# Start-up of the first token block: deferred transposes and the two-term split of the normalised tokens for the feed-forward

A Trainium2 kernel in Tile, reviewed for correctness before it was run.

## The reference

~~~python
import numpy as np
import jax
import jax.numpy as jnp
def _softmax(x, axis=-1):
    return jax.nn.softmax(x, axis=axis)
def _gelu(x):
    return jax.nn.gelu(x, approximate=True)
def _silu(x):
    return jax.nn.silu(x)
def _sigmoid(x):
    return jax.nn.sigmoid(x)
def _layernorm(x, axis=-1, eps=1e-05):
    m = jnp.mean(x, axis=axis, keepdims=True)
    v = jnp.var(x, axis=axis, keepdims=True)
    return (x - m) / jnp.sqrt(v + eps)
def _scatter_add(tgt, idx, src, axis=0):
    return tgt.at[idx].add(src)
def _segment_sum(src, seg, n):
    return jax.ops.segment_sum(src, seg, n)
kernel_name = 'mk_recurrent_d1_jaxref_r4_53a5fc'
def setup_inputs(seed: int=0):
    np.random.seed(seed)
    _w = jnp.asarray
    def _L0_attn_setup():
        import jax, jax.numpy as jnp
        import numpy as np
        B, S, HID = (2, 512, 512)
        H, D, K = (16, 128, 4)
        ROPE_BASE = 1000000.0
        EPS_NORM = 1e-06
        def _silu(u):
            return u * jax.nn.sigmoid(u)
        def _causal_dwconv(x_bsc, w_ck):
            C, Kw = w_ck.shape
            y = jax.lax.conv_general_dilated(x_bsc.transpose(0, 2, 1), w_ck[:, None, :], (1,), [(Kw - 1, 0)], dimension_numbers=('NCH', 'OIH', 'NCH'), feature_group_count=C)
            return y.transpose(0, 2, 1)
        def _lag(u, s):
            if s == 0:
                return u
            pad = [(0, 0), (s, 0)] + [(0, 0)] * (u.ndim - 2)
            return jnp.pad(u, pad)[:, :u.shape[1]]
        key = jax.random.key(seed)
        ks = jax.random.split(key, 12)
        p = lambda k, shape: jax.random.normal(k, shape, jnp.float32) * 0.02
        x = jax.random.normal(ks[0], (B, S, HID), jnp.float32)
        return {'x': x, 'Wq': p(ks[1], (HID, H * D)), 'Wk': p(ks[2], (HID, H * D)), 'Wv': p(ks[3], (HID, H * D)), 'Wz': p(ks[4], (HID, H * D)), 'Wa': p(ks[5], (HID, H)), 'Wb': p(ks[6], (HID, H)), 'conv_q_w': p(ks[7], (H * D, K)), 'conv_k_w': p(ks[8], (H * D, K)), 'conv_v_w': p(ks[9], (H * D, K)), 'norm_w': jnp.ones((H * D,), jnp.float32), 'Wout': p(ks[10], (H * D, HID))}
    _L0_attn_in = _L0_attn_setup()
    def _L0_ffn_setup():
        import jax, jax.numpy as jnp
        import numpy as np
        @jax.custom_vjp
        def ste_sign(x):
            return jnp.sign(x)
        def _ste_fwd(x):
            return (jnp.sign(x), None)
        def _ste_bwd(_, g):
            return (g,)
        ste_sign.defvjp(_ste_fwd, _ste_bwd)
        D_MODEL = 512
        D_HIDDEN = 2048
        key = jax.random.key(seed)
        k_x, k_up, k_dn = jax.random.split(key, 3)
        x = jax.random.normal(k_x, (2, 512, D_MODEL), dtype=jnp.float32)
        up_weight = jax.random.normal(k_up, (D_HIDDEN, D_MODEL), dtype=jnp.float32) * 0.02
        down_weight = jax.random.normal(k_dn, (D_MODEL, D_HIDDEN), dtype=jnp.float32) * 0.02
        up_scale = jnp.ones((D_HIDDEN,), dtype=jnp.float32)
        down_scale = jnp.ones((D_MODEL,), dtype=jnp.float32)
        output_scale = jnp.ones((1,), dtype=jnp.float32)
        return {'x': x, 'up_weight': up_weight, 'down_weight': down_weight, 'up_scale': up_scale, 'down_scale': down_scale, 'output_scale': output_scale}
    _L0_ffn_in = _L0_ffn_setup()
    _d = {'L0_attn_x': _L0_attn_in['x'], 'L0_attn_Wq': _L0_attn_in['Wq'], 'L0_attn_Wk': _L0_attn_in['Wk'], 'L0_attn_Wv': _L0_attn_in['Wv'], 'L0_attn_Wz': _L0_attn_in['Wz'], 'L0_attn_Wa': _L0_attn_in['Wa'], 'L0_attn_Wb': _L0_attn_in['Wb'], 'L0_attn_conv_q_w': _L0_attn_in['conv_q_w'], 'L0_attn_conv_k_w': _L0_attn_in['conv_k_w'], 'L0_attn_conv_v_w': _L0_attn_in['conv_v_w'], 'L0_attn_norm_w': _L0_attn_in['norm_w'], 'L0_attn_Wout': _L0_attn_in['Wout'], 'L0_ffn_up_weight': _L0_ffn_in['up_weight'], 'L0_ffn_down_weight': _L0_ffn_in['down_weight'], 'L0_ffn_up_scale': _L0_ffn_in['up_scale'], 'L0_ffn_down_scale': _L0_ffn_in['down_scale'], 'L0_ffn_output_scale': _L0_ffn_in['output_scale']}
    _x0 = _d['L0_attn_x']
    _d['L0_attn_x'] = jax.random.normal(jax.random.fold_in(jax.random.key(seed), 1), (1, 2048, 512), dtype=_x0.dtype)
    del _x0
    return _d
def reference(L0_attn_x, L0_attn_Wq, L0_attn_Wk, L0_attn_Wv, L0_attn_Wz, L0_attn_Wa, L0_attn_Wb, L0_attn_conv_q_w, L0_attn_conv_k_w, L0_attn_conv_v_w, L0_attn_norm_w, L0_attn_Wout, L0_ffn_up_weight, L0_ffn_down_weight, L0_ffn_up_scale, L0_ffn_down_scale, L0_ffn_output_scale):
    def _L0_attn_ref(x, Wq, Wk, Wv, Wz, Wa, Wb, conv_q_w, conv_k_w, conv_v_w, norm_w, Wout):
        import jax, jax.numpy as jnp
        import numpy as np
        B, S, HID = (2, 512, 512)
        H, D, K = (16, 128, 4)
        ROPE_BASE = 1000000.0
        EPS_NORM = 1e-06
        def _silu(u):
            return u * jax.nn.sigmoid(u)
        def _causal_dwconv(x_bsc, w_ck):
            C, Kw = w_ck.shape
            y = jax.lax.conv_general_dilated(x_bsc.transpose(0, 2, 1), w_ck[:, None, :], (1,), [(Kw - 1, 0)], dimension_numbers=('NCH', 'OIH', 'NCH'), feature_group_count=C)
            return y.transpose(0, 2, 1)
        def _lag(u, s):
            if s == 0:
                return u
            pad = [(0, 0), (s, 0)] + [(0, 0)] * (u.ndim - 2)
            return jnp.pad(u, pad)[:, :u.shape[1]]
        Bc, Sc, _ = x.shape
        q = _silu(x @ Wq)
        k = _silu(x @ Wk)
        v = _silu(x @ Wv)
        z = x @ Wz
        a = x @ Wa
        b = x @ Wb
        q = _causal_dwconv(q, conv_q_w)
        k = _causal_dwconv(k, conv_k_w)
        v = _causal_dwconv(v, conv_v_w)
        q = q.reshape(Bc, Sc, H, D)
        k = k.reshape(Bc, Sc, H, D)
        v = v.reshape(Bc, Sc, H, D)
        inv = 1.0 / ROPE_BASE ** (jnp.arange(0, D, 2, dtype=jnp.float32) / D)
        fr = jnp.arange(Sc, dtype=jnp.float32)[:, None] * inv[None, :]
        cos = jnp.concatenate([jnp.cos(fr), jnp.cos(fr)], -1)[None, :, None, :]
        sin = jnp.concatenate([jnp.sin(fr), jnp.sin(fr)], -1)[None, :, None, :]
        def rot_half(u):
            u1, u2 = jnp.split(u, 2, axis=-1)
            return jnp.concatenate([-u2, u1], axis=-1)
        q = q * cos + rot_half(q) * sin
        k = k * cos + rot_half(k) * sin
        q = q / jnp.maximum(jnp.linalg.norm(q, axis=-1, keepdims=True), 1e-12)
        k = k / jnp.maximum(jnp.linalg.norm(k, axis=-1, keepdims=True), 1e-12)
        scale = 1.0 / D ** 0.5
        out = jnp.zeros_like(v)
        for s in range(K):
            k_s = _lag(k, s)
            v_s = _lag(v, s)
            a_s = _lag(a, s)
            attn = jnp.einsum('bshd,bshd->bsh', q, k_s) * scale
            gate = jax.nn.sigmoid(a_s * b)
            out = out + (attn * gate)[..., None] * v_s
        out = out.reshape(Bc, Sc, H * D)
        rms = jax.lax.rsqrt(jnp.mean(out * out, axis=-1, keepdims=True) + EPS_NORM)
        out = out * rms * norm_w * _silu(z)
        return out @ Wout
    def _L0_ffn_ref(x, up_weight, down_weight, up_scale, down_scale, output_scale):
        import jax, jax.numpy as jnp
        import numpy as np
        @jax.custom_vjp
        def ste_sign(x):
            return jnp.sign(x)
        def _ste_fwd(x):
            return (jnp.sign(x), None)
        def _ste_bwd(_, g):
            return (g,)
        ste_sign.defvjp(_ste_fwd, _ste_bwd)
        D_MODEL = 512
        D_HIDDEN = 2048
        up_w = ste_sign(up_weight)
        down_w = ste_sign(down_weight)
        hidden = jnp.einsum('bsd,hd->bsh', x, up_w) * up_scale
        hidden = jax.nn.relu(hidden)
        out = jnp.einsum('bsh,dh->bsd', hidden, down_w) * down_scale
        return out * output_scale
    x = L0_attn_x
    xn = _layernorm(x, axis=-1)
    s = _L0_attn_ref(xn, L0_attn_Wq, L0_attn_Wk, L0_attn_Wv, L0_attn_Wz, L0_attn_Wa, L0_attn_Wb, L0_attn_conv_q_w, L0_attn_conv_k_w, L0_attn_conv_v_w, L0_attn_norm_w, L0_attn_Wout)
    g = _silu(_L0_ffn_ref(xn, L0_ffn_up_weight, L0_ffn_down_weight, L0_ffn_up_scale, L0_ffn_down_scale, L0_ffn_output_scale))
    x = x + s * g
    return x
_drawn_inputs = setup_inputs
def setup_inputs(seed=0):
    import zlib
    import numpy as np
    out = dict(_drawn_inputs(seed))
    spreads = {'L0_attn_norm_w': (1.0, 0.2),
     'L0_ffn_up_scale': (1.0, 0.2),
     'L0_ffn_down_scale': (1.0, 0.2)}
    factors = {}
    for name, (base, spread) in spreads.items():
        noise = np.random.default_rng([zlib.crc32(name.encode()), seed]).standard_normal(out[name].shape)
        drawn = base * np.exp(spread * noise) if base else spread * noise
        out[name] = jnp.asarray(drawn.astype(out[name].dtype))
    for name, factor in factors.items():
        out[name] = (out[name] * factor).astype(out[name].dtype)
    return out
~~~

## The kernel before

This version read memory that it had not written, or went out of bounds:

~~~text
RuntimeError: Attempt to read data for sbuf tensor xnT_58 (id: 6) accessed memory that's partially uninitialized
~~~

~~~python
from contextlib import ExitStack
import numpy as np
import concourse.bass as bass
import concourse.tile as tile
from concourse import mybir
from concourse._compat import with_exitstack
from concourse.masks import make_identity
F32 = mybir.dt.float32
F32R = mybir.dt.float32r
AF = mybir.ActivationFunctionType
ALU = mybir.AluOpType
PSUM = bass.MemoryType.PSUM
P = 128
S = 2048
HID = 512
H = 16
D = 128
LAGS = 4
HALO = LAGS - 1
CH = H * D
KC = HID // P
NP = H // 2
TB = 512
NTB = S // TB
TC = TB // P
NT = S // P
LW = P // LAGS
FF = 2048
NFC = FF // P
ROPE_BASE = 1000000.0
EPS_LN = 1e-5
EPS_RMS = 1e-6
NORM_MIN = 1e-12
class InOrder:
    def __init__(self, tc, engine):
        self.tc, self.engine = tc, engine
    def __getattr__(self, op):
        def run(*args, **kwargs):
            return self.tc.keep_in_program_order(getattr(self.engine, op)(*args, **kwargs))
        return run
@with_exitstack
def recurrent_layer(ctx: ExitStack, tc: tile.TileContext, a: dict, out: bass.AP):
    nc = tc.nc
    pe, dve = InOrder(tc, nc.tensor), InOrder(tc, nc.vector)
    pool = InOrder(tc, nc.gpsimd)
    act = InOrder(tc, nc.scalar)
    loads = {"by": nc.sync}
    const = ctx.enter_context(tc.tile_pool(name="const", bufs=1))
    xnT = const.tile([P, KC, HALO + S], F32, name="xnT")
    ss_acc = const.tile([P, NT], F32, name="ss_acc")
    ident = const.tile([P, P], F32, name="ident")
    of_head = const.tile([P, NP, LW], F32, name="of_head")
    turns = const.tile([P, 4], F32, name="turns")
    w_ab = const.tile([P, KC, LW], F32, name="w_ab")
    no_ab = const.tile([LW, HALO], F32, name="no_ab")
    of_heads = const.tile([P, NP // 2, LW], F32, name="of_heads")
    ones = const.tile([P, LW], F32, name="ones")
    eps_ln = const.tile([P, 1], F32, name="eps_ln")
    eps_rms = const.tile([P, 1], F32, name="eps_rms")
    conv_w = const.tile([P, 3, NP, 2, LAGS], F32, name="conv_w")
    norm_w = const.tile([P, NP, 2], F32, name="norm_w")
    up_scale = const.tile([P, NFC], F32, name="up_scale")
    kept = {n: const.tile([P, NP, 2, HALO], F32, name=f"kept_{n}") for n in ("rq", "rk", "rv", "k", "v")}
    kept_r = const.tile([LW, HALO], F32, name="kept_r")
    dram = ctx.enter_context(tc.tile_pool(name="dram", bufs=1, space=bass.MemoryType.DRAM))
    s_dram = dram.tile([S, HID], F32, name="s_dram")
    ln_dram = [dram.tile([2, TB], F32, name=f"ln_dram{b}") for b in range(NTB)]
    ab_dram = dram.tile([LW, HALO + S], F32, name="ab_dram")
    ss_dram = dram.tile([NTB, TB], F32, name="ss_dram")
    signs_dram = {n: dram.tile([P, NFC, HID], F32R, name=f"{n}_signs") for n in ("up", "down")}
    f_dram = dram.tile([TB, HID], F32, name="f_dram")
    co_dram = [dram.tile([LAGS, LW, TB], F32, name=f"co_dram{b}") for b in range(NTB)]
    att = ctx.enter_context(ExitStack())
    mm = att.enter_context(tc.tile_pool(name="mm", bufs=6, space=PSUM))
    sums = att.enter_context(tc.tile_pool(name="sums", bufs=1, space=PSUM))
    qk = att.enter_context(ExitStack())
    qks = qk.enter_context(tc.tile_pool(name="qks", bufs=1))
    make_identity(nc, ident)
    nc.vector.memset(ones, 1.0)
    nc.vector.memset(eps_ln, EPS_LN)
    nc.vector.memset(eps_rms, EPS_RMS)
    nc.vector.memset(xnT[:, :, 0:HALO], 0.0)
    for n in kept:
        nc.gpsimd.memset(kept[n], 0.0)
    nc.gpsimd.memset(kept_r, 0.0)
    nc.gpsimd.memset(no_ab, 0.0)
    def small_loads():
        nc.sync.dma_start(conv_w, a["conv_w"])
        nc.sync.dma_start(w_ab, a["w_ab"])
        nc.sync.dma_start(ab_dram[:, 0:HALO], no_ab)
        nc.sync.dma_start(turns, a["turns"])
        nc.sync.dma_start(of_head, a["of_head"])
        nc.sync.dma_start(of_heads, a["of_heads"])
        nc.sync.dma_start(norm_w, a["norm_w"])
        nc.sync.dma_start(up_scale, a["up_scale"])
    gates = {}
    def first_layer_norm():
        mv = qks.tile([P, TC, 2], F32, tag="mv", name="mv0", bufs=2)
        rstd = qks.tile([P, TC], F32, tag="rstd", name="rstd0", bufs=2)
        x_in = qks.tile([P, TC, HID], F32, tag="pr", name="x_in0", bufs=2)
        def measure(c):
            st = qks.tile([P, 6], F32, tag="st", name=f"st{c}", bufs=2)
            dve.bn_stats(st, x_in[:, c, :])
            dve.bn_aggr(mv[:, c, :], st)
            one = slice(c, c + 1)
            act.activation(rstd[:, one], mv[:, one, 1], AF.Sqrt, bias=eps_ln)
        def normalise(c):
            one = slice(c, c + 1)
            dve.reciprocal(rstd[:, one], rstd[:, one])
            dve.tensor_scalar(
                x_in[:, c, :], x_in[:, c, :], mv[:, c, 0:1], rstd[:, one], ALU.subtract, ALU.mult
            )
        def transpose(c):
            tp = mm.tile([P, KC, P], F32, tag="mm", name=f"tp{c}")
            for k in range(KC):
                pe.transpose(tp[:, k, :], x_in[:, c, k * P : (k + 1) * P], ident)
            act.copy(xnT[:, :, HALO + c * P : HALO + (c + 1) * P], tp)
        for c in range(TC):
            nc.sync.dma_start(x_in[:, c, :], a["x"][c * P : (c + 1) * P, :])
        for half in range(2):
            for c in range(2 * half, 2 * half + 2):
                measure(c)
            for c in range(2 * half, 2 * half + 2):
                normalise(c)
        transpose(0)
        idle_work(TB // 2)
        transpose(1)
        idle_work(TB // 2)
        def second_half():
            transpose(2)
            transpose(3)
        return second_half
    means = {}
    means = {}
    def statistics(b, c):
        if c == 0:
            means[b] = qks.tile([P, TC, 2], F32, tag="mv", name=f"mv{b}", bufs=2)
            nc.sync.dma_start(xnT[:, :, HALO + b * TB : HALO + (b + 1) * TB], a["xT"][b])
        t = b * TC + c
        x_in = qks.tile([P, HID], F32, tag="x_in", name=f"x_in{t}", bufs=1)
        nc.sync.dma_start(x_in, a["x"][t * P : (t + 1) * P, :])
        st = qks.tile([P, 6], F32, tag="st", name=f"st{t}", bufs=2)
        dve.bn_stats(st, x_in)
        dve.bn_aggr(means[b][:, c, :], st)
    def centre(b):
        mv = means.pop(b)
        ln = qks.tile([P, 2, TC], F32, tag="ln", name=f"ln{b}", bufs=2)
        nc.scalar.mul(ln[:, 0, :], mv[:, :, 0], -1.0)
        nc.scalar.activation(ln[:, 1, :], mv[:, :, 1], AF.Sqrt, bias=eps_ln)
        dve.reciprocal(ln[:, 1, :], ln[:, 1, :])
        for i in range(2):
            nc.sync.dma_start(ln_dram[b][i].rearrange("(c p) -> p c", p=P), ln[:, i, :])
        less = ln_dram[b][0:1].partition_broadcast(P)
        for k in range(KC):
            nc.gpsimd.dma_start(
                xnT[:, k : k + 1, HALO + b * TB : HALO + (b + 1) * TB], less, accum_op=ALU.add
            )
    def divide(b):
        rstd = qks.tile([P, TB], F32, tag="rq", name=f"rstd{b}", bufs=1)
        nc.sync.dma_start(rstd, ln_dram[b][1].partition_broadcast(P))
        at = xnT[:, :, HALO + b * TB : HALO + (b + 1) * TB]
        dve.tensor_tensor(at, at, rstd.unsqueeze(1).to_broadcast([P, KC, TB]), ALU.mult)
    def gate_products(b):
        chunks = mm.tile([P, TB], F32, tag="mm", name=f"ab{b}")
        for k in range(KC):
            pe.matmul(
                chunks[LW * k : LW * k + LW, :],
                w_ab[:, k, :],
                xnT[:, k, HALO + b * TB : HALO + (b + 1) * TB],
                start=True,
                stop=True,
                tile_position=(0, LW * k),
            )
        ab = qks.tile([P, TB], F32, tag="rk", name=f"ab_sb{b}", bufs=1)
        nc.scalar.copy(ab, chunks)
        to = ab_dram[:, HALO + b * TB : HALO + (b + 1) * TB]
        nc.gpsimd.dma_start(to, ab[0:LW, :])
        for k in range(1, KC):
            nc.gpsimd.dma_start(to, ab[LW * k : LW * k + LW, :], accum_op=ALU.add)
    def gate(b):
        g = qks.tile([P, TB], F32, tag="gate", name=f"gate{b}", bufs=1)
        other = qks.tile([P, TB], F32, tag="rk", name=f"gate_b{b}", bufs=1)
        for r in range(0, P, H):
            lo = HALO + b * TB - r // LW
            nc.sync.dma_start(g[r : r + H, :], ab_dram[0:H, lo : lo + TB])
            nc.sync.dma_start(other[r : r + H, :], ab_dram[H:, HALO + b * TB : HALO + (b + 1) * TB])
        dve.tensor_tensor(g, g, other, ALU.mult)
        nc.scalar.activation(g, g, AF.Sigmoid)
        gates[b] = g
    weights = {}
    def load(pool, n, p, b):
        w = pool.tile([P, KC, 2 * P], F32, tag="w", name=f"w{n}{p}_{b}", bufs=3)
        loads["by"].dma_start(w, a[f"w{n}"][p])
        weights[n] = w
    def with_halo(pool, name, tag, bufs, p, b):
        t = pool.tile([P, 2, HALO + TB], F32, tag=tag, name=f"{name}_{p}_{b}", bufs=bufs)
        nc.scalar.copy(t[:, :, 0:HALO], kept[name][:, p])
        return t
    def keep_halo(name, t, p, b):
        if b < NTB - 1:
            nc.scalar.copy(kept[name][:, p], t[:, :, TB : TB + HALO])
    def first_product(to, second_half):
        pps = [mm.tile([P, TB], F32, tag="mm", name=f"pq{j}_0_0") for j in range(2)]
        for lo in range(0, TB, TB // 2):
            for j in range(2):
                for k in range(KC):
                    pe.matmul(
                        pps[j][:, lo : lo + TB // 2],
                        weights["q"][:, k, j * P : (j + 1) * P],
                        xnT[:, k, HALO + lo : HALO + lo + TB // 2],
                        start=(k == 0),
                        stop=(k == KC - 1),
                    )
                if lo == j == 0:
                    second_half()
        for j in range(2):
            nc.scalar.activation(to[:, j, :], pps[j], AF.Silu)
    def project(n, p, b, to):
        if n == "q" and p == b == 0:
            first_product(to, second_half)
            return
        for j in range(2):
            pp = mm.tile([P, TB], F32, tag="mm", name=f"p{n}{j}_{p}_{b}")
            for k in range(KC):
                pe.matmul(
                    pp,
                    weights[n][:, k, j * P : (j + 1) * P],
                    xnT[:, k, HALO + b * TB : HALO + (b + 1) * TB],
                    start=(k == 0),
                    stop=(k == KC - 1),
                )
            nc.scalar.activation(to[:, j, :], pp, AF.Silu)
    def raw_of(pool, n, p, b, bufs=2):
        raw = with_halo(pool, f"r{n}", "raw", bufs, p, b)
        project(n, p, b, raw[:, :, HALO:])
        keep_halo(f"r{n}", raw, p, b)
        return raw
    def convolve(i, p, raw, to):
        for j in range(2):
            nc.scalar.mul(to[:, j, :], raw[:, j, HALO:], conv_w[:, i, p, j, LAGS - 1 : LAGS])
            for w in range(LAGS - 2, -1, -1):
                dve.scalar_tensor_tensor(
                    to[:, j, :],
                    raw[:, j, w : w + TB],
                    conv_w[:, i, p, j, w : w + 1],
                    to[:, j, :],
                    ALU.mult,
                    ALU.add,
                )
    banks = {}
    dots_due = []
    squares_due = []
    outputs_due = []
    def queries(p, b):
        if p or b:
            load(qks, "q", p, b)
        q = qks.tile([P, LAGS, 2, TB], F32, tag="q", name=f"q_{p}_{b}", bufs=1)
        q0 = q[:, LAGS - 1]
        convolve(0, p, raw_of(qks, "q", p, b), q0)
        return q
    def turn(q):
        q0, q1 = q[:, LAGS - 1], q[:, LAGS - 2]
        nc.scalar.mul(q1, q0, turns[:, 0:1])
        for j in range(2):
            dve.scalar_tensor_tensor(
                q1[:, j, :], q0[:, 1 - j, :], turns[:, 2 - j : 3 - j], q1[:, j, :], ALU.mult, ALU.add
            )
        for s in range(2, LAGS):
            at = LAGS - 1 - s
            dve.scalar_tensor_tensor(
                q[:, at], q[:, at + 1], turns[:, 3:4], q[:, at + 2], ALU.mult, ALU.subtract
            )
    def products(p, b, q, between=None, beside_k=None):
        n = f"_{p}_{b}"
        load(qks, "k", p, b)
        q0 = q[:, LAGS - 1]
        k = with_halo(qks, "k", "k", 1, p, b)
        raw = raw_of(qks, "k", p, b)
        if p % 2 == 0:
            sum_squares()
        convolve(1, p, raw, k[:, :, HALO:])
        keep_halo("k", k, p, b)
        if between:
            between()
        turn(q)
        if beside_k:
            beside_k()
        sq = [qks.tile([P, 2, TB], F32, tag=f"sq{j}", name=f"sq{j}" + n, bufs=2 - j) for j in range(2)]
        for j in range(2):
            nc.scalar.activation(sq[j][:, 0], q0[:, j], AF.Square)
            nc.scalar.activation(sq[j][:, 1], k[:, j, HALO:], AF.Square)
        nc.gpsimd.dma_start(sq[0], sq[1], accum_op=ALU.add)
        squares_due.append((p, sq[0]))
        def product(to, j, lo, hi):
            k0 = k[:, j, lo : lo + TB]
            k_lags = bass.AP(k0.tensor, k0.offset, [k0.ap[0], [1, hi - lo], k0.ap[1]])
            dve.tensor_tensor(to, q[:, lo:hi, j, :], k_lags, ALU.mult)
        pr = qks.tile([P, LAGS, TB], F32, tag="pr", name="pr0" + n, bufs=2)
        product(pr, 0, 0, LAGS)
        if not b or p % 2 == 0:
            pr1 = qks.tile([P, LAGS, TB], F32, tag="pr", name="pr1" + n, bufs=2)
            product(pr1, 1, 0, LAGS)
            if b:
                nc.gpsimd.dma_start(pr, pr1, accum_op=ALU.add)
            elif p < NP - 1:
                dve.tensor_tensor(pr, pr, pr1, ALU.add)
        else:
            product(q[:, :, 1], 1, 0, LAGS)
            if p == 1:
                nc.gpsimd.dma_start(pr, q[:, :, 1], accum_op=ALU.add)
            else:
                dve.tensor_tensor(pr, pr, q[:, :, 1], ALU.add)
        if not b:
            prs = [pr, pr1] if p == NP - 1 else [pr]
            dots_due.append([p, prs, of_head[:, p], p == NP - 1, True])
            return
        for h in range(0, P, D // 2):
            first, second = slice(h, h + D // 4), slice(h + D // 4, h + D // 2)
            if p % 2 == 0:
                nc.gpsimd.dma_start(pr[first], pr[second], accum_op=ALU.add)
            else:
                both = dots_due[-1][1][0]
                nc.gpsimd.dma_start(both[second], pr[first])
                nc.gpsimd.dma_start(both[second], pr[second], accum_op=ALU.add)
        if p % 2 == 0:
            dots_due.append([p, [pr], of_heads[:, p // 2], p == NP - 2, False])
        else:
            dots_due[-1][-1] = True
    def add(to, s, heads, src, start, stop):
        rows = to[LW * s : LW * s + LW, :]
        pe.matmul(rows, heads, src, start=start, stop=stop, tile_position=(0, LW * s))
    def sum_squares():
        if not squares_due:
            return
        if squares_due[0][0] == 0:
            banks["squares"] = sums.tile([P, TB], F32, tag="squares", name="squares")
        for p, sq in squares_due:
            for i in (1, 0):
                add(banks["squares"], 2 * (p % 2) + 1 - i, of_head[:, p], sq[:, i, :], p < 2, p >= NP - 2)
        squares_due.clear()
    def sum_dots():
        p, prs, heads, last, _ = dots_due.pop(0)
        if p == 0:
            banks["dots"] = sums.tile([P, TB], F32, tag="dots", name="dots")
        for pr in prs:
            for s in range(LAGS):
                src = pr[:, LAGS - 1 - s, :]
                add(banks["dots"], s, heads, src, p == 0, last and pr is prs[-1])
    def sums_of_o(b):
        so = mm.tile([P, TB], F32, tag="mm", name=f"so{b}")
        for j in range(2):
            add(so, j, ones, squares[b][:, j], True, True)
        row = vs.tile([P, HID], F32, tag="part", name=f"so_sb{b}", bufs=3)
        nc.scalar.copy(row[0 : 2 * LW], so[0 : 2 * LW])
        nc.gpsimd.dma_start(ss_dram[b : b + 1], row[0:1])
        nc.gpsimd.dma_start(ss_dram[b : b + 1], row[LW : LW + 1], accum_op=ALU.add)
    squares = {}
    rows = {}
    def norms(b):
        sqs = banks["squares"]
        r = qks.tile([P, HALO + TB], F32, tag="r", name=f"r{b}", bufs=1)[0 : 2 * LW]
        nc.scalar.copy(r[0:LW, 0:HALO], kept_r)
        sq2 = qks.tile([P, TB], F32, tag="rk", name=f"sq2{b}", bufs=1)[0 : 2 * LW]
        nc.scalar.copy(sq2, sqs[2 * LW :, :])
        norm = r[:, HALO:]
        dve.tensor_tensor(norm, sq2, sqs[0 : 2 * LW, :], ALU.add)
        dve.tensor_scalar_max(norm, norm, NORM_MIN * NORM_MIN)
        nc.scalar.activation(norm, norm, AF.Sqrt)
        rows[b] = r
    def norms_in_rows(b):
        r = rows[b]
        dve.reciprocal(r[:, HALO:], r[:, HALO:])
        if b < NTB - 1:
            nc.scalar.copy(kept_r, r[0:LW, TB : TB + HALO])
        rk = qks.tile([P, TB], F32, tag="rk", name=f"rk{b}", bufs=1)
        rq = qks.tile([P, TB], F32, tag="rq", name=f"rq{b}", bufs=1)
        for s in range(LAGS):
            at = slice(LW * s, LW * s + LW)
            nc.sync.dma_start(rq[at, :], r[LW :, HALO:])
            nc.sync.dma_start(rk[at, :], r[0:LW, HALO - s : HALO - s + TB])
        rows[b] = rk, rq
    def coefficients(b):
        dots = banks["dots"]
        rk, rq = rows.pop(b)
        dve.tensor_tensor(rq, rq, gates.pop(b), ALU.mult)
        dve.scalar_tensor_tensor(rk, dots, 1.0 / D**0.5, rk, ALU.mult, ALU.mult)
        dve.tensor_tensor(rk, rk, rq, ALU.mult)
        nc.sync.dma_start(co_dram[b].rearrange("s r t -> (s r) t"), rk)
    gated = {}
    def values(p, b, raw):
        v = with_halo(vs, "v", "v", 1, p, b)
        convolve(2, p, raw, v[:, :, HALO:])
        keep_halo("v", v, p, b)
        return v
    def load_wo(p, b):
        wo = vs.tile([P, 2, HID], F32, tag="wo", name=f"wo_{p}_{b}", bufs=3)
        loads["by"].dma_start(wo, a["wo"][p])
        return wo
    def gates_of_output(p, b):
        z = vs.tile([P, 2, TB], F32, tag="z", name=f"z_{p}_{b}", bufs=1)
        project("z", p, b, z)
        return z
    def weighted(p, b, v):
        n = f"_{p}_{b}"
        o = vs.tile([P, 2, TB], F32, tag="o", name="o" + n, bufs=1)
        for s in range(LAGS):
            if s % 2 == 0:
                bc = vs.tile([P, 2, TB], F32, tag="bc", name=f"bc{s}" + n, bufs=3)
                for h in range(2):
                    row = co_dram[b][s : s + 2, 2 * p + h, :]
                    loads["by"].dma_start(
                        bc[h * D // 2 : (h + 1) * D // 2], row.partition_broadcast(D // 2)
                    )
            b2 = bc[:, s % 2].unsqueeze(1).to_broadcast([P, 2, TB])
            v_s = v[:, :, HALO - s : HALO - s + TB]
            if s == 0:
                dve.tensor_tensor(o, v_s, b2, ALU.mult)
            else:
                te = vs.tile([P, 2, TB], F32, tag="te", name=f"te{s}" + n, bufs=2)
                dve.tensor_tensor(te, v_s, b2, ALU.mult)
                dve.tensor_tensor(o, o, te, ALU.add)
        if p == 0:
            squares[b] = vs.tile([P, 2, TB], F32, tag="ss", name=f"ss{b}", bufs=1)
            nc.scalar.activation(squares[b], o, AF.Square)
        else:
            o2 = vs.tile([P, 2, TB], F32, tag="o2", name="o2" + n, bufs=1)
            nc.scalar.activation(o2, o, AF.Square)
            pool.dma_start(squares[b], o2, accum_op=ALU.add)
        return o
    def gated_output(p, b, o, z, wo):
        oz = vs.tile([P, 2, TB], F32, tag="oz", name=f"oz_{p}_{b}", bufs=3)
        for j in range(2):
            dve.scalar_tensor_tensor(
                oz[:, j, :], o[:, j, :], norm_w[:, p, j : j + 1], z[:, j, :], ALU.mult, ALU.mult
            )
        gated[p] = oz, wo
        if p % 2 == 1:
            pairs = gated.pop(p - 1), gated.pop(p)
            outputs_due.append(lambda midway: output_projection(p, b, midway, *pairs))
        if p == NP - 1:
            outputs_due.append(lambda midway: sums_of_o(b))
    def output_projection(p, b, midway, *pairs):
        for c in range(TC):
            if midway and c == TC // 2:
                midway()
            po = mm.tile([P, HID], F32, tag="mm", name=f"po{c}_{p}_{b}")
            for i, (of, w) in enumerate(pairs):
                for j in range(2):
                    pe.matmul(
                        po,
                        of[:, j, c * P : (c + 1) * P],
                        w[:, j, :],
                        start=(i == 0 and j == 0),
                        stop=(i == 1 and j == 1),
                    )
            part = vs.tile([P, HID], F32, tag="part", name=f"part{c}_{p}_{b}", bufs=3)
            nc.scalar.copy(part, po)
            t = b * TC + c
            rows = s_dram[t * P : (t + 1) * P, :]
            if p == 1:
                nc.gpsimd.dma_start(rows, part)
            else:
                nc.gpsimd.dma_start(rows, part, accum_op=ALU.add)
    def output_projections(midway=None):
        if midway and not outputs_due:
            midway()
        while outputs_due:
            outputs_due.pop(0)(midway)
            midway = None
    first_due = []
    def step(p, b, beside_q=None, beside_k=None):
        at = b >= 0
        change = p == 0 and at
        q = queries(p, b + 1)
        if beside_q:
            beside_q()
        if change and b:
            sum_squares()
            norms(b)
        due = bool(dots_due) and dots_due[0][-1]
        if change and not b:
            def beside_k():
                norms(b)
                norms_in_rows(b)
        products(p, b + 1, q, (lambda: norms_in_rows(b)) if change and b else None, beside_k)
        if p == NP - 1 and b + 2 < NTB:
            gate_products(b + 2)
        if at:
            load(vs, "v", p, b)
            raw = raw_of(vs, "v", p, b, 1)
        if first_due:
            first_due.pop()()
        if at:
            v = values(p, b, raw)
        midway = sum_dots if due else None
        late = at and p == 2
        if not late:
            output_projections(midway)
        if change:
            coefficients(b)
        if at:
            load(vs, "z", p, b)
            wo = load_wo(p, b)
            z = gates_of_output(p, b)
            if late:
                output_projections(midway)
            out_of = lambda: gated_output(p, b, weighted(p, b, v), z, wo)
            if change:
                first_due.append(out_of)
            else:
                out_of()
        if p == 1 and at:
            gate(b + 1)
        if b + 2 < NTB:
            if p < TC:
                statistics(b + 2, p)
            if p == TC - 1:
                centre(b + 2)
            elif p == 5:
                divide(b + 2)
    still = qks.tile([P, 2, HALO + TB], F32, tag="raw", name="still", bufs=2)
    nc.vector.memset(still[:, 0, :], 0.0)
    unread = mm.tile([P, TB], F32, tag="mm", name="unread")
    def idle_work(n):
        pe.matmul(unread[:, 0:n], still[:, 0, 0:P], still[:, 0, 0:n], start=True, stop=True)
    for n in (TB, TB, TB // 2):
        idle_work(n)
    second_half = first_layer_norm()
    load(qks, "q", 0, 0)
    small_loads()
    def in_two_terms(pool, x, tag, bufs, shape, name):
        hi = pool.tile(shape, F32R, tag=f"{tag}_hi", name=f"{name}_hi", bufs=bufs)
        lo = pool.tile(shape, F32R, tag=f"{tag}_lo", name=f"{name}_lo", bufs=bufs)
        dve.tensor_copy(hi, x)
        dve.tensor_tensor(lo, x, hi, ALU.subtract)
        return hi, lo
    def tokens(b):
        return xnT[:, :, HALO + b * TB : HALO + (b + 1) * TB]
    def up_projection(ph, pool, f, b, up_f, xs):
        for k in range(KC):
            for i, term in enumerate(xs):
                pe.matmul(
                    ph,
                    up_f[:, k, :],
                    term[:, k, :],
                    start=(k == 0 and i == 0),
                    stop=(k == KC - 1 and i == 1),
                )
        hid = pool.tile([P, TB], F32, tag="hid", name=f"hid{f}_{b}", bufs=3)
        nc.scalar.activation(hid, ph, AF.Relu, scale=up_scale[:, f : f + 1])
        return in_two_terms(pool, hid, "hid", 5, [P, TB], f"hid{f}_{b}")
    G = 4
    with tc.tile_pool(name="pre", bufs=1, side="right") as pre:
        signs = {}
        def fetch(g, which):
            for f in range(G * g, G * g + G):
                raw = pre.tile([P, HID], F32, tag="raw", name=f"pre_{which}_raw{f}", bufs=4)
                src = a[which][f]
                nc.sync.dma_start(raw, src.rearrange("p k m -> p (k m)") if which == "up" else src)
                sign = pre.tile([P, HID], F32R, tag="sign", name=f"pre_{which}{f}", bufs=8)
                nc.scalar.activation(sign, raw, AF.Sign)
                nc.gpsimd.dma_start(signs_dram[which][:, f], sign)
                signs[which, f] = sign
        hids = {}
        def ups(lo, hi):
            for f in range(lo, hi):
                up_f = signs.pop(("up", f)).rearrange("p (k m) -> p k m", k=KC)
                ph = mm.tile([P, TB], F32, tag="mm", name=f"ph{f}")
                hids[f] = up_projection(ph, pre, f, 0, up_f, xs)
        def downs(g, lo, hi):
            for c in range(lo, hi):
                pf = mm.tile([P, HID], F32, tag="mm", name=f"pf{g}_{c}")
                for f in range(G * g, G * g + G):
                    for i, term in enumerate(hids[f]):
                        pe.matmul(
                            pf,
                            term[:, c * P : (c + 1) * P],
                            signs["down", f],
                            start=(f == G * g and i == 0),
                            stop=(f == G * g + G - 1 and i == 1),
                        )
                part = pre.tile([P, HID], F32, tag="part", name=f"f{g}_{c}", bufs=3)
                nc.scalar.copy(part, pf)
                to = f_dram[c * P : (c + 1) * P, :]
                if g == 0:
                    nc.gpsimd.dma_start(to, part)
                else:
                    nc.gpsimd.dma_start(to, part, accum_op=ALU.add)
        xs = in_two_terms(pre, tokens(0), "xs", 1, [P, KC, TB], "xs0")
        for p in range(NP):
            g = p // 2
            if p == 0:
                def first_ups():
                    fetch(0, "up")
                    ups(0, G)
                step(p, -1, None, first_ups)
            elif p % 2 == 0:
                step(p, -1, lambda: ups(G * g, G * g + 2), lambda: ups(G * g + 2, G * g + G))
            else:
                step(p, -1, lambda: downs(g, 0, 2), lambda: downs(g, 2, TC))
            if p < NP - 1:
                fetch((p + 1) // 2, "down" if p % 2 == 0 else "up")
            if p == 0:
                gate_products(0)
            elif p == 2:
                gate(0)
    vs = att.enter_context(tc.tile_pool(name="vs", bufs=1, side="right"))
    for b in range(NTB - 1):
        for p in range(NP):
            step(p, b)
    last = NTB - 1
    loads["by"] = InOrder(tc, nc.sync)
    load(vs, "v", 0, last)
    raw = raw_of(vs, "v", 0, last, 1)
    load(vs, "v", 1, last)
    load(vs, "z", 0, last)
    sum_squares()
    norms(last)
    norms_in_rows(last)
    v = values(0, last, raw)
    raw = raw_of(vs, "v", 1, last, 1)
    load(vs, "v", 2, last)
    wo = load_wo(0, last)
    z_weights = {0: weights["z"]}
    load(vs, "z", 1, last)
    z_weights[1] = weights["z"]
    sum_dots()
    coefficients(last)
    output_projections()
    qk.close()
    ffw = ctx.enter_context(tc.tile_pool(name="ffw", bufs=1))
    up = ffw.tile([P, NFC, HID], F32R, name="up")
    NFD = 4
    first_down = ffw.tile([P, NFD, HID], F32R, name="first_down")
    down_scale = ffw.tile([P, HID], F32, name="down_scale")
    out_scale = ffw.tile([P, 1], F32, name="out_scale")
    rms = ffw.tile([P, NT], F32, name="rms")
    def ups_ahead(f, ph):
        hids.append((1, f, up_projection(ph, ffw, f, 1, up_of(f), xs)))
    def up_of(f):
        return up[:, f].rearrange("p (k m) -> p k m", k=KC)
    v_weights = {}
    for p in range(NP + 1):
        if 1 < p < NP:
            weights["v"] = v_weights.pop(p)
            raw = raw_of(vs, "v", p, last, 1)
        if p:
            weights["z"] = z_weights.pop(p - 1)
            z = gates_of_output(p - 1, last)
        if p % 2 == 1:
            output_projections()
        if 1 < p < NP:
            load(vs, "z", p, last)
            z_weights[p] = weights["z"]
        if 0 < p < NP:
            v = values(p, last, raw)
        if p and p + 2 < NP:
            load(vs, "v", p + 2, last)
        if p + 2 < NP:
            v_weights[p + 2] = weights["v"]
        if p:
            gated_output(p - 1, last, o, z, wo)
        if p < NP:
            o = weighted(p, last, v)
        if 0 < p < NP:
            wo = load_wo(p, last)
        if p < NP:
            some = slice(2 * p, 2 * p + 2)
            pool.dma_start(up[:, some], signs_dram["up"][:, some])
        else:
            pool.dma_start(first_down, signs_dram["down"][:, 0:NFD])
        if p == 4:
            xs = in_two_terms(ffw, tokens(1), "xs", 1, [P, KC, TB], "xs1")
    hids = []
    for f in range(2):
        ups_ahead(f, mm.tile([P, TB], F32, tag="mm", name=f"ph{f}_1"))
    output_projections()
    nc.sync.dma_start(down_scale, a["down_scale"].partition_broadcast(P))
    nc.sync.dma_start(out_scale, a["out_scale"].partition_broadcast(P))
    nc.sync.dma_start(ss_acc, ss_dram.rearrange("b (c p) -> p (b c)", p=P))
    nc.scalar.activation(rms, ss_acc, AF.Sqrt, bias=eps_rms, scale=1.0 / CH)
    dve.reciprocal(rms, rms)
    att.close()
    with tc.tile_pool(name="ff", bufs=1, side="right") as ff, tc.tile_pool(
        name="ph", bufs=3, space=PSUM
    ) as phs, tc.tile_pool(name="pf", bufs=1, space=PSUM) as pfs:
        down = ff.tile([P, NFC - NFD, HID], F32R, name="down")
        for f in range(NFD, NFC, G):
            nc.gpsimd.dma_start(down[:, f - NFD : f - NFD + G], signs_dram["down"][:, f : f + G])
        def ends(b, banks=None):
            loaded = []
            for c in range(TC):
                t = b * TC + c
                rows = slice(t * P, (t + 1) * P)
                x = ff.tile([P, HID], F32, tag="x", name=f"x{t}", bufs=4)
                nc.sync.dma_start(x, a["x"][rows, :])
                y = ff.tile([P, HID], F32, tag="y", name=f"y{t}", bufs=4)
                nc.sync.dma_start(y, s_dram[rows, :])
                g = ff.tile([P, HID], F32, tag="g", name=f"g{t}", bufs=4)
                if not banks:
                    nc.sync.dma_start(g, f_dram[rows, :])
                loaded.append((rows, x, y, g))
            def scale(c):
                g = loaded[c][-1]
                dve.scalar_tensor_tensor(
                    g, banks[c] if banks else g, out_scale, down_scale, ALU.mult, ALU.mult
                )
            def silu(c):
                g = loaded[c][-1]
                nc.scalar.activation(g, g, AF.Silu)
            def by_y(c):
                _, _, y, g = loaded[c]
                t = b * TC + c
                dve.scalar_tensor_tensor(g, y, rms[:, t : t + 1], g, ALU.mult, ALU.mult)
            def plus_x(c):
                rows, x, _, g = loaded[c]
                dve.tensor_tensor(g, g, x, ALU.add)
                nc.sync.dma_start(out[rows, :], g)
            def gate(c):
                silu(c)
                by_y(c)
                plus_x(c)
            if b == last:
                return scale, silu, by_y, plus_x
            return scale, gate
        def down_projection(c, f, terms):
            for i, term in enumerate(terms):
                pe.matmul(
                    pf[c],
                    term[:, c * P : (c + 1) * P],
                    first_down[:, f] if f < NFD else down[:, f - NFD],
                    start=(f == 0 and i == 0),
                    stop=(f == NFC - 1 and i == 1),
                )
        for b in range(1, NTB):
            pf = [pfs.tile([P, HID], F32, name=f"pf{c}") for c in range(TC)]
            for f in range(2, NFC + 2):
                ub, uf = (b, f) if f < NFC else (b + 1, f - NFC)
                if uf == 0 and ub < NTB:
                    xs = ahead
                if ub < NTB:
                    ph = phs.tile([P, TB], F32, name="ph")
                    hids.append((ub, uf, up_projection(ph, ffw, uf, ub, up_of(uf), xs)))
                if b == 1 and f == 2:
                    scale, gate = ends(0)
                if b == 1 and f in (6, 8, 10, 12):
                    scale(f // 2 - 3)
                    gate(f // 2 - 3)
                if b > 1 and f < 2 + TC:
                    gate(f - 2)
                if f == NFC - 4 and b + 1 < NTB:
                    ahead = in_two_terms(
                        ff if b == 1 else ffw, tokens(b + 1), "xs", 1, [P, KC, TB], f"xs{b + 1}"
                    )
                if b == last and f >= NFC - 3:
                    continue
                _, df, terms = hids.pop(0)
                for c in range(TC):
                    down_projection(c, df, terms)
            if b == last:
                scale, silu, by_y, plus_x = ends(b, pf)
                n = len(hids)
                def downs(c, lo, hi):
                    for _, df, terms in hids[lo:hi]:
                        down_projection(c, df, terms)
                    if hi == n:
                        scale(c)
                        silu(c)
                downs(0, 0, n - 1)
                downs(1, 0, 2)
                downs(0, n - 1, n)
                downs(1, 2, n)
                by_y(0)
                plus_x(0)
                by_y(1)
                downs(2, 0, n)
                plus_x(1)
                by_y(2)
                downs(3, 0, n)
                plus_x(2)
                by_y(3)
                plus_x(3)
            else:
                scale, gate = ends(b, pf)
                for c in range(TC):
                    scale(c)
def _by_pairs(w):
    w = w.reshape(*w.shape[:-1], NP, 2, 2, D // 2)
    return np.swapaxes(w, -2, -3).reshape(*w.shape[:-4], NP, 2, P)
def _laid_out(i):
    a = {"x": i["L0_attn_x"].reshape(S, HID)}
    a["xT"] = a["x"].reshape(NTB, TB, KC, P).transpose(0, 3, 2, 1)
    for n in "qkvz":
        w = _by_pairs(i[f"L0_attn_W{n}"].reshape(KC, P, CH))
        a[f"w{n}"] = w.transpose(2, 1, 0, 3, 4).reshape(NP, P, KC, 2 * P)
    a["wo"] = _by_pairs(i["L0_attn_Wout"].T).transpose(1, 3, 2, 0)
    w_ab = np.concatenate([i[f"L0_attn_W{n}"] for n in "ab"], axis=1)
    a["w_ab"] = w_ab.reshape(KC, P, LW).transpose(1, 0, 2)
    conv = [_by_pairs(i[f"L0_attn_conv_{n}_w"].T) for n in "qkv"]
    a["conv_w"] = np.stack(conv).transpose(4, 0, 2, 3, 1)
    a["norm_w"] = _by_pairs(i["L0_attn_norm_w"]).transpose(2, 0, 1)
    a["up"] = i["L0_ffn_up_weight"].reshape(NFC, P, KC, P).transpose(0, 3, 2, 1)
    a["down"] = i["L0_ffn_down_weight"].T.reshape(NFC, P, HID)
    a["up_scale"] = i["L0_ffn_up_scale"].reshape(NFC, P).T
    a["down_scale"] = i["L0_ffn_down_scale"]
    a["out_scale"] = i["L0_ffn_output_scale"]
    return a
def _constants():
    f = np.float32
    inv = f(1.0) / f(ROPE_BASE) ** (np.arange(0, D, 2, dtype=f) / f(D))
    turn = np.tile(inv.astype(np.float64), 2)
    turns = np.stack([np.cos(turn), np.sin(turn), -np.sin(turn), 2 * np.cos(turn)], axis=1)
    row = np.arange(LW) % H
    half = np.arange(P) // 64
    of_head = (row[None, None, :] == 2 * np.arange(NP)[None, :, None] + half[:, None, None])
    second = np.arange(P) % 64 // 32
    head = 4 * np.arange(NP // 2)[None, :] + (2 * second + half)[:, None]
    of_heads = row[None, None, :] == head[:, :, None]
    return {
        "of_heads": of_heads.astype(f),
        "turns": turns.astype(f),
        "of_head": of_head.astype(f),
    }
def kernel(**inputs):
    import concourse.bacc as bacc
    from concourse.bass_utils import run_bass_kernel_spmd
    inputs = {n: np.asarray(v) for n, v in inputs.items()}
    laid = {**_laid_out(inputs), **_constants()}
    nc = bacc.Bacc("TRN2", target_bir_lowering=False, num_devices=1)
    arrays, args = {}, {}
    for n, v in laid.items():
        v = np.ascontiguousarray(v)
        arrays[f"in_{n}_dram"] = v
        args[n] = nc.dram_tensor(
            f"in_{n}_dram", v.shape, mybir.dt.from_np(v.dtype), kind="ExternalInput"
        ).ap()
    out = nc.dram_tensor("out_0_dram", (S, HID), F32, kind="ExternalOutput").ap()
    with tile.TileContext(nc) as tc:
        recurrent_layer(tc, args, out)
    r = run_bass_kernel_spmd(nc, [arrays], core_ids=[0])
    return r.results[0]["out_0_dram"].reshape(1, S, HID)
~~~

## The change

The opening overlaps the layer norm and transposes of the first 512 tokens with the first query product, so chunks 2 and 3 are transposed between that product's matmuls. The feed-forward needs the whole normalised block as a high and a low F32R term, `xs`. The change makes that split part of the deferred work: `second_half` first runs the remaining transposes, then builds `xs`. `ups` finds `xs` through the closure when the first up-projections are issued.

~~~diff
--- before.py
+++ after.py
@@ -125,12 +125,9 @@
         transpose(0)
         idle_work(TB // 2)
         transpose(1)
         idle_work(TB // 2)
-        def second_half():
-            transpose(2)
-            transpose(3)
-        return second_half
+        return lambda: (transpose(2), transpose(3))
     means = {}
     means = {}
     def statistics(b, c):
         if c == 0:
@@ -524,9 +521,9 @@
     def idle_work(n):
         pe.matmul(unread[:, 0:n], still[:, 0, 0:P], still[:, 0, 0:n], start=True, stop=True)
     for n in (TB, TB, TB // 2):
         idle_work(n)
-    second_half = first_layer_norm()
+    other_chunks = first_layer_norm()
     load(qks, "q", 0, 0)
     small_loads()
     def in_two_terms(pool, x, tag, bufs, shape, name):
         hi = pool.tile(shape, F32R, tag=f"{tag}_hi", name=f"{name}_hi", bufs=bufs)
@@ -585,9 +582,13 @@
                 if g == 0:
                     nc.gpsimd.dma_start(to, part)
                 else:
                     nc.gpsimd.dma_start(to, part, accum_op=ALU.add)
-        xs = in_two_terms(pre, tokens(0), "xs", 1, [P, KC, TB], "xs0")
+        xs = None
+        def second_half():
+            nonlocal xs
+            other_chunks()
+            xs = in_two_terms(pre, tokens(0), "xs", 1, [P, KC, TB], "xs0")
         for p in range(NP):
             g = p // 2
             if p == 0:
                 def first_ups():
~~~

## The check

The check is the build for the chip, then a run in the instruction-level simulator with its race detector on. The run must end, and the outputs must be finite and agree with the reference within bounds. The ways it can end:

A. it passes
B. a data race: two accesses to the same memory (SBUF, PSUM or DRAM) that nothing orders, a PSUM bank conflict among them
C. a semaphore race: a wait that different increments can meet, or an increment or clear that is not ordered with a wait and can change what the wait sees
D. deadlock or hang: instructions wait on each other for ever, whether the build finds the cycle, the simulator stops, or the run times out
E. NaN or inf turns up in an output or on the way
F. wrong values: finite, but they differ from the reference by more than the check allows
G. a read of memory that was never written or still holds another tile's data, or an access out of bounds
H. the build refuses the kernel: no space, an operand or instruction that the hardware rules do not allow, or a check of the builder such as low-precision accumulation
I. the chip stops the program with an error

## The review, before the run

**Initialisation of `xnT`, the earlier failure.** The split reads `tokens(0)`, columns 3 to 514 of `xnT`.
- `first_layer_norm` itself runs only `transpose(0)` and `transpose(1)`, which fill columns 3 to 258.
- The rest comes from `return lambda: (transpose(2), transpose(3))`.
- The new `second_half` calls `other_chunks()` and then `in_two_terms`, so all four `act.copy(xnT[...], tp)` writes are traced before the DVE reads. Tile therefore has real dependencies to wait on.
- The first half of `first_product` reads columns 3 to 258. The second half reads 259 to 514, and it is issued after `if lo == j == 0: second_half()`.
- - The other readers of block 0 come later, among them the k projection, `gate_products(0)` and the other pairs.

**Is `xs` set before use?** The call chain is `step(0, -1)`, `queries(0, 0)`, `raw_of`, `project`, `first_product`, `second_half`.
- The first `ups` runs in `first_ups`, passed as `beside_k`, which `products` calls after `queries` has returned.
- `nonlocal xs` binds to the local of `recurrent_layer`, where `xs = None` exists.
- `project` reads `second_half` as a closure cell that is filled before the first step.
- - The guard `n == "q" and p == b == 0` holds once, since later steps call `queries(p, b + 1)` with another pair or with block 1 or above. The single-slot `xs_hi` and `xs_lo` are written once in `pre`, inside its `with`.

**Deadlock.** DVE is kept in program order, so the split stands ahead of the q convolution.
- It waits for the copies of `tp2` and `tp3`, which wait for PE. PE waits for four `pq0` matmuls, the q weights, columns 3 to 258 of `xnT` and x rows that DVE normalised earlier. Nothing in that chain needs a later DVE instruction.
- The `mm` tag has six slots, first written in the order `unread`, `tp0`, `tp1`, `pq0`, `tp2`, `tp3`, `pq1`. The seventh takes a slot already finished with: `unread` ends with the last `idle_work`, and `tp0` with its copy.
- `x_in0` holds one of two `pr` slots until transpose 3. `pr0` takes the other, and `pr1` follows once those transposes are done.
- `still` holds one of two `raw` slots and ends with the last `idle_work`, before the k raw tile needs it.
- The earlier version got through the build with the same pools, tags and PE order.

**PSUM.** Banks are six `mm` plus `squares` and `dots`, eight in all.
- Each `pps[j]` carries two accumulation groups in one bank, columns 0–255 and 256–511. The second `start=True` comes after the first group's `k == KC - 1`.
- The Trainium skill's "PSUM — Partial Sum Buffer" page says that a starting matmul clears written-bits and leaves data. The first half's sums therefore survive until the Silu reads the bank.
- The transposes interleaved with these products go to other banks.

**Races.** The split's operands are tracked tiles: `xnT` written by ACT, `xs` written by DVE and read by PE. `statistics(1, 0)` writes other columns of `xnT`. No manual semaphore is touched.

**Space, dtypes, numerics.** Shapes are unchanged: `[P, KC, TB]` F32R, two tiles of 8 KiB per partition. The hi and lo arithmetic is the same, only later.

**The rest, which the earlier run did not reach.**
- `sum_squares` fills all four 32-row groups before `norms` reads them, and only the k rows of the `r` halo are read.
- The `turn` recurrence gives lags 1 to 3, with signs matching `rot_half`.
- `s_dram` rows are written plainly at `p == 1` before any accumulate.
- `ss_dram` is complete before `ss_acc` is loaded.
- On the last block five hidden pairs remain (2 + 14 − 11), which equals the five slots.

**Least trusted place:** the call to `second_half` in the middle of `first_product`, because it ties PE, ACT and DVE order together. The traces above close it. What remains is the chance of a fault in later code that the earlier stop kept hidden.

Chances: A 0.87, B 0.02, C 0.01, D 0.02, E 0.01, F 0.03, G 0.03, H 0.005, I 0.005.

Forecast: A

## The result

The version passed the check.

## Why

The earlier run decides the main point. It stopped with `Attempt to read data for sbuf tensor xnT_58 (id: 6) accessed memory that's partially uninitialized`. In that version `xs = in_two_terms(pre, tokens(0), "xs", 1, [P, KC, TB], "xs0")` stood before the loop over pairs. At that point only `transpose(0)` and `transpose(1)` had been issued, so columns 3 to 258 of `xnT` were written and columns 259 to 514 were not. No write of those columns came earlier in the code, so the read had nothing to wait for.

The new `second_half` calls `other_chunks()` first and `in_two_terms` second. The copies `act.copy(xnT[:, :, HALO + c * P : HALO + (c + 1) * P], tp)` for chunks 2 and 3 now precede the split in the code. Tile orders the DVE reads behind them. With those two lines of `second_half` exchanged, the same unwritten columns would be read (not run).

The name `xs` is bound in time. `step` calls `queries` first, which reaches `first_product` and `second_half`. `products` runs `beside_k`, here `first_ups`, only afterwards. Without `nonlocal xs`, the assignment would make a local variable. `ups` would then hand `None` to `up_projection`, whose `enumerate(xs)` would raise, and the build script would stop (not run).

The split in its new place in the code closes no cycle:
- The split waits for the copies of chunks 2 and 3.
- The copies wait for the PE transposes.
- Those transposes stand behind four matmuls that need the q weights and columns 3 to 258.
- `x_in` was normalised for all four chunks inside `first_layer_norm`.

No step there needs a DVE instruction that comes after the split. If `normalise` for chunks 2 and 3 were also deferred until after the split, the transposes, issued ahead of it, would not wait for it: they would take rows that are not yet normalised, and the values would be wrong (not run).

The `mm` tag has six slots. The first seven tiles written are `unread`, `tp0`, `tp1`, `pq0`, `tp2`, `tp3` and `pq1`. The seventh can take a slot whose tile is finished, `unread` or `tp0`.

In `first_product`, each `pps[j]` receives two groups in one bank, in columns 0 to 255 and then 256 to 511. The second group's `start=(k == 0)` comes after the first group's last matmul, and nothing accumulates into the first columns again. The Trainium skill's "PSUM — Partial Sum Buffer" page says that such a start clears the written-bits and leaves the data. On a chip, interleaving the two column halves at each `k` would overwrite partial sums: after the second half's start, the first half's next matmul would find its bits clear (not run).

The pass also covers everything downstream that the earlier stop hid: the later blocks, the DRAM accumulations and the final down-projections. The evidence does not show how close the outputs are to the bounds, nor how much start-up time the deferral gains or loses. The error text does not name the reading instruction. That it was the split follows from the code: before the change, no other read of columns 259 to 514 stood ahead of their writes.

## On a chip

The pass is from the simulator, so a run on a chip and its timing are not shown. The two column groups in one `pps[j]` bank agree with what the "PSUM — Partial Sum Buffer" page of the Trainium skill reports as measured on trn2. How F32R rounding of the `hi` and `lo` terms behaves on a chip rests on nothing shown.

## The review in hindsight

The forecast was right. The deciding step was to compare the columns that `tokens(0)` reads, 3 to 514, with the columns that two transposes fill, 3 to 258. The review then showed that the new `second_half` puts "all four `act.copy(xnT[...], tp)` writes" before the DVE reads.

It next followed the call chain from `step(0, -1)` to `second_half` to show that `xs` is bound before `first_ups`. It also asked whether the DVE, holding the split ahead of the q convolution, could wait on its own later work. These are the risks that the move brings: order of write and read, binding of the closure, and a cycle through in-order engines.

One supporting line is weaker than the rest. "The earlier version got through the build with the same pools, tags and PE order" says nothing about the split's waits for the copies of chunks 2 and 3, because the split stood ahead of those copies in the code then. The review did not lean on it, since the dependency chain had been worked through separately.

## What to carry to other kernels

When part of a tile's producer is deferred into a callback, list the column range that each consumer reads and check that every write of it stands earlier in the code. Tile can order a read only behind writes already issued, as the earlier stop on `xnT` shows. When a consumer is moved into the callback to repair this, check also that its result is bound before first use and that its new place on an in-order engine waits on nothing, the release of a tile's slot included, that comes later on that engine.
